# A change to a kernel

A Trainium2 kernel in raw Bass. Each change is traced through the code before it is run; then its result is given, and at the end why.

## The inputs

From the reference program:

~~~python
kernel_name = 'mk_conv_seq_d2_conv_nhwc512_r4_1bac5c'
~~~

The reference program's inputs, by name, type and shape:

~~~text
x: float32 [4, 16, 16, 128]
L0_conv_ln_g: float32 [128]
L0_conv_ln_b: float32 [128]
L0_conv_wq: float32 [128, 128]
L0_conv_bq: float32 [128]
L0_conv_wv: float32 [128, 128]
L0_conv_bv: float32 [128]
L0_conv_dw_w: float32 [128, 1, 7, 7]
L0_conv_dw_b: float32 [128]
L0_conv_pw_w: float32 [2, 128, 1, 1]
L0_conv_mq_w: float32 [128, 128]
L0_conv_mq_b: float32 [128]
L0_conv_mk_w: float32 [128, 128]
L0_conv_mk_b: float32 [128]
L0_conv_mv_w: float32 [128, 128]
L0_conv_mv_b: float32 [128]
L0_conv_mo_w: float32 [128, 128]
L0_conv_mo_b: float32 [128]
L0_conv_mlp_w: float32 [128, 128]
L0_conv_mlp_b: float32 [128]
L1_conv_gn_gamma: float32 [128]
L1_conv_gn_beta: float32 [128]
L1_conv_wq: float32 [128, 128]
L1_conv_bq: float32 [128]
L1_conv_wk: float32 [128, 128]
L1_conv_bk: float32 [128]
L1_conv_wv: float32 [128, 128]
L1_conv_bv: float32 [128]
L1_conv_wo: float32 [128, 128]
L1_conv_bo: float32 [128]
~~~

## The kernel

This version passes the check below. Parts that the changes do not touch are left out, as marked.

~~~python
from contextlib import ExitStack
import concourse.bass as bass
from concourse import mybir
from concourse.alu_op_type import AluOpType as ALU
F32 = mybir.dt.float32
BF16 = mybir.dt.bfloat16
ACT = mybir.ActivationFunctionType
AX = mybir.AxisListType
P = 128
B, H, W, C = 4, 16, 16, 128
HW = H * W
S = HW // P
T = B * S
NH = 8
HD = C // NH
G = 2
PAIRS = NH // 2
KS, R = 7, 2
OH, OW = H // R, W // R
PIX = OH * OW
VW = 2 * HD + 2
LN_EPS, GN_EPS = 1e-5, 1e-6
# ... lines 23 to 32 left out
SHIFTS = sorted(((sy, sx) for sy in SHIFT_1D for sx in SHIFT_1D), key=lambda s: s != (0, 0))
# ... lines 34 to 50 left out
def build(nc, x, early, fold, mid, late, rows, ln_rows, out):
    ctx = ExitStack()
    with ctx:
        def sb(name, shape, dt=F32):
            return ctx.enter_context(nc.sbuf_tensor(name, shape, dt))
# ... lines 56 to 59 left out
        bank = [bank0] + [score[:, j] for j in range(PAIRS)] + [ctx.enter_context(nc.psum_tensor(f"bank{i}", [P, 512], F32)) for i in range(5, 8)]
# ... lines 61 to 65 left out
        ones_row = sb("ones_row", [1, P])
        ones_col = sb("ones_col", [P, 1])
        warm = sb("warm", [P, P], BF16)
        eps = sb("eps", [P, 1])
        scratch = sb("scratch", [P, 4])
        neg_half = sb("neg_half", [P, B])
        def w(name):
            for n, (at, _) in PLACE.items():
                if name in at:
                    return packs[n][:, at[name][0]:at[name][1]]
            raise KeyError(name)
        def r(name):
            i = ROWS.index(name)
            return row[:, i * C:(i + 1) * C]
# ... lines 80 to 87 left out
        colsum = sb("colsum", [1, C])
        q_bias = sb("q_bias", [P, HW])
        m_q = sb("m_q", [P, C])
# ... lines 91 to 97 stand in the diff
        mlp_wg = sb("mlp_wg", [P, C])
        msa_bias = sb("msa_bias", [P, C])
        out_bias = sb("out_bias", [P, C])
# ... lines 101 to 114 left out
        sampled = sb("sampled", [P, B, PIX])
        k_t = sb("k_t", [P, B, PIX])
# ... lines 117 to 119 left out
        s_sub = sb("s_sub", [P, 2, NH, PIX])
# ... lines 121 to 123 left out
        att_t = sb("att_t", [P, 2, P])
        z = sb("z", [P, T, C])
        zst = sb("zst", [P, T, 6])
# ... lines 127 to 137 stand in the diff
        gmean = sb("gmean", [P, B])
        dev2 = sb("dev2", [P, B])
        gve = sb("gve", [P, B])
        grs = sb("grs", [P, B])
        x_gn = sb("x_gn", [P, B, HW])
        q1 = sb("q1", [P, B, HW])
        k1 = sb("k1", [P, B, HW])
        v1 = sb("v1", [P, B, S, C + 1])
        nmax1 = sb("nmax1", [P, T])
        p1 = sb("p1", [P, 2, S, HW])
        p1_t = sb("p1_t", [P, 2, S, S, P])
        rec1 = sb("rec1", [P, T])
        y = sb("y", [P, T, C])
        stages = {
            "loads and constants": """x_in0 x_in1 x_in2 early_in fold_in mid_in late_in rows_in lnrow_in xst_in
# ... lines 153 to 164 stand in the diff
        }
        s = {n: sem(n) for group in stages.values() for n in group.split()}
        block = ctx.enter_context(nc.Block())
# ... lines 168 to 172 left out
        def conv_views(n, g, k):
# ... lines 174 to 177 left out
            dst = bank[5][k * BLK:(k + 1) * BLK, 0:G * PIX].rearrange("p (yb x) -> p yb x", x=OW)[:, G * y0:G * y1, x0:x1_]
# ... lines 179 to 181 left out
            return bank[5 + i % 3]
        ATT_T, MSA = slice(HW, HW + P), slice(HW + P, HW + 2 * P)
        def value_half(copy, eng, e, g, done):
            h = slice(e * PIX, (e + 1) * PIX)
            eng.wait_ge(s["v_mm"], g + 1)
            eng.wait_ge(s["vones_set"], 1)
            copy(v_blk[h, 2 * g:2 * g + 2, :, e * HD:(e + 1) * HD].rearrange("p b j d -> p (b j) d"),
                 bank[0][h, 0:G * PAIRS * HD].rearrange("p (n d) -> p n d", d=HD)).then_inc(done, 1)
        def query_image(b):
            at = HW if b == 1 else 0
            return bank[max(b - 1, 0)][:, at:at + HW]
        def probs_out(copy, eng, b, t):
            eng.wait_ge(s[f"p1t{t}_mm"], b + 1)
            if b >= 2:
                eng.wait_ge(s["av1_mm"], 2 * (b - 2) + t + 1)
# ... lines 197 to 202 stand in the diff
        def _(sp):
            for b in range(G):
                sp.dma_start(x_hw[:, S * b:S * b + S, :], x_hw_dram[:, b]).then_inc(s[f"x_in{b}"], 16)
            sp.dma_start(packs["early"][:, :], early).then_inc(s["early_in"], 16)
            sp.dma_start(row[:, :], rows).then_inc(s["rows_in"], 16)
            sp.dma_start(x_hw[:, halves(1), :].rearrange("p (b s) c -> p b s c", s=S), x_hw_dram[:, G:B]).then_inc(s["x_in2"], 16)
# ... lines 209 to 212 left out
            sp.dma_start(packs["late"][:, :], late).then_inc(s["late_in"], 16)
# ... lines 214 to 216 left out
            for i in (T - 2, T - 1):
                sp.wait_ge(s["y_ok"], i + 1)
                t = i % S
                sp.dma_start(out_dram[:, B - 1, t * C:(t + 1) * C], y[:, i, :]).then_inc(s["y_out"], 16)
            sp.wait_ge(s["y_out"], 16 * (B + 1))
        @block.gpsimd
        def _(pool):
# ... lines 224 to 237 left out
            def norm_affine(h):
# ... lines 239 to 241 left out
                pool.tensor_tensor(x_g[:, t], x_hat[:, t], gb[:, 0:C].unsqueeze(1).to_broadcast([P, 4, C]), ALU.mult).then_inc(s["xg_ok"], 1)
                pool.wait_ge(s["xg_ok"], h + 1)
                pool.tensor_tensor(x_ln[:, t], x_g[:, t], gb[:, C:2 * C].unsqueeze(1).to_broadcast([P, 4, C]), ALU.add).then_inc(s["xln_ok"], 1)
            norm_affine(0)
            pool.wait_ge(s["mid_in"], 16)
            pool.tensor_copy(v_blk[:, :, :, 2 * HD:VW],
                             w("ones_mask").unsqueeze(1).unsqueeze(1).to_broadcast([P, B, PAIRS, 2])).then_inc(s["vones_set"], 1)
            norm_affine(1)
            pool.wait_ge(s["bilin_ok"], G)
            pool.wait_ge(s["msabias_ok"], 1)
            pool.wait_ge(s["xst_in"], 16)
            pool.tensor_tensor(x_res[:, :, :], x_st[:, :, :].rearrange("p b (s c) -> p (b s) c", s=S),
                               msa_bias[:, :].unsqueeze(1).to_broadcast([P, T, C]), ALU.add).then_inc(s["xres_ok"], 1)
            pool.wait_ge(s["k_ok"], 1)
            pool.tensor_tensor(k_blk[:, :, G:B].rearrange("p e b q -> p e (b q)"), k_t[:, G:B].rearrange("p b q -> p (b q)").unsqueeze(1).to_broadcast([P, 2, G * PIX]),
                               w("head_of").unsqueeze(2).to_broadcast([P, 2, G * PIX]), ALU.mult).then_inc(s["kblk_p"], 1)
            pool.wait_ge(s["late_in"], 16)
            pool.tensor_scalar(mlp_wg[:, :], w("mlp_w"), w("ln_g"), None, ALU.mult).then_inc(s["mlpw_ok"], 1)
# ... lines 260 to 270 stand in the diff
                pool.tensor_tensor(grs[:, i], gve[:, i], neg_half[:, i], ALU.pow).then_inc(s["grs_ok"], 1)
            z_scale(0)
            pool.tensor_scalar(wq1g[:, :], w("wq1"), w("gn_gamma"), None, ALU.mult)
            pool.tensor_scalar(wk1g[:, :], w("wk1"), w("gn_gamma"), None, ALU.mult)
# ... lines 275 to 287 stand in the diff
            act.wait_ge(s["consts"], 1)
            act.activation(scratch[:, 0:1], eps[:, :], ACT.Sqrt)
            act.wait_ge(s["aggr"], 4)
            act.activation(sd[:, halves(0)], mv[:, halves(0), 1], ACT.Sqrt, bias=eps[:, 0:1]).then_inc(s["sdev"], 1)
            act.wait_ge(s["qbias_mm"], 1)
            act.copy(q_bias[:, :].rearrange("c (r s n) -> c r s n", r=2, s=S),
                     bank[5][:, 0:C].rearrange("c (r n) -> c r n", r=2).unsqueeze(2).to_broadcast([P, 2, S, C // 2])).then_inc(s["qbias_ok"], 1)
            act.wait_ge(s["aggr"], 8)
            act.activation(sd[:, halves(1)], mv[:, halves(1), 1], ACT.Sqrt, bias=eps[:, 0:1]).then_inc(s["sdev"], 1)
            act.wait_ge(s["shift_ok"], 1)
            for i in range(4, T):
                act.activation(x_hat[:, i], x_hw[:, i], ACT.Identity, scale=rstd[:, i:i + 1],
                               bias=shift[:, i - 4:i - 3]).then_inc(s["hat_a"], 1)
            def phases_out(g):
                act.wait_ge(s["move_a"], g + 1)
                act.copy(q_ph[:, g, 0:2].rearrange("p k n -> p (k n)"), bank[3][:, 0:2 * G * PIX]).then_inc(s["qph_a"], 1)
            def gelu_half(g):
                act.wait_ge(s["conv_mm"], g + 1)
                act.activation(o_act[:, 2 * g:2 * g + 2].rearrange("c b y x -> c y b x"),
                               bank[5][:, 0:G * PIX].rearrange("c (y b x) -> c y b x", b=G, x=OW), ACT.Gelu, bias=w("dw_b")).then_inc(s["gelu_ok"], 1)
# ... lines 308 to 310 left out
            def hats_half(g):
# ... lines 312 to 314 left out
                act.activation(hat_y[:, g].rearrange("p s q -> p (s q)"), abs_y[:, g], ACT.Relu, scale=-1.0, bias=1.0).then_inc(s["hy_ok"], 1)
# ... lines 316 to 320 left out
            act.copy(m_kv[:, :], bank[7][:, 0:2 * C]).then_inc(s["m_kv_ok"], 1)
            tanh_half(0)
            act.wait_ge(s["foldq_mm"], 1)
            act.copy(m_q[:, :], bank[6][:, 0:C]).then_inc(s["m_q_ok"], 1)
            hats_half(0)
            for j, name in enumerate(("mq_b", "mk_b", "mv_b")):
                act.activation(cols[:, j:j + 1], bank[6][:, C + j:C + j + 1], ACT.Identity,
                               bias=w(name)).then_inc(s["cols_ok"], 1)
            act.wait_ge(s["cols_ok"], 3)
            act.wait_ge(s["qh_mm"], 1)
            act.activation(qh[:, 0:512], bank[4][:, :], ACT.Identity, bias=cols[:, 0:1]).then_inc(s["qh_ok"], 1)
            value_half(act.copy, act, 1, 0, s["v_odd"])
            gelu_half(1)
            act.activation(scratch[:, 2:3], eps[:, :], ACT.Exp)
# ... lines 335 to 345 stand in the diff
                act.activation(qh[:, 512:1024], bank[7][:, :], ACT.Identity, bias=cols[:, 0:1]).then_inc(s["qh_ok"], 1)
            def key_out():
                act.wait_ge(s["k_mm"], 2)
                act.activation(k_t[:, G:B, :].rearrange("c b q -> c (b q)"), bank[7][:, 0:G * PIX], ACT.Identity,
                               bias=cols[:, 1:2]).then_inc(s["k_ok"], 1)
            def exp_tile(i):
                act.wait_ge(s["pt_mm"], i + 1)
                if i >= 2:
                    act.wait_ge(s["av_mm"], i - 1)
                act.activation(p_t[:, i % 2].rearrange("p j q -> p (j q)"), tile_bank(i)[:, :], ACT.Exp).then_inc(s["exp_ok"], 1)
            def att_tile(i):
                act.wait_ge(s["attt_mm"], i + 1)
# ... lines 358 to 392 stand in the diff
            gelu_image(3)
            def value_copy(b):
                act.wait_ge(s["v1_mm"], b + 1)
                act.copy(v1[:, b, :, 0:C], bank[1][:, 0:HW].rearrange("p (s c) -> p s c", s=S)).then_inc(s["v1_ok"], 1)
            def exp_image(b):
# ... lines 398 to 400 left out
                for t in range(S):
                    act.activation(p1[:, b % 2, t], bank[5 + b % 2][:, t * HW:(t + 1) * HW], ACT.Exp,
                                   bias=nmax1[:, 2 * b + t:2 * b + t + 1]).then_inc(s["p1_ok"], 1)
# ... lines 404 to 419 left out
        def _(dve):
# ... lines 421 to 457 left out
            scale = (H / R) / 2 * 0.5 * (W - 1)
            def rows_apart(g):
                dve.wait_ge(s["tanh_ok"], g + 1)
                dve.wait_ge(s["mid_in"], 16)
                dve.scalar_tensor_tensor(out=dist_y[:, g], in0=tanh[:, g, 1].unsqueeze(1).to_broadcast([P, S, G * PIX]), scalar=scale,
                                         in1=gy, op0=ALU.mult, op1=ALU.add).then_inc(s["dy_ok"], 1)
            def sample_weights(g):
                dve.scalar_tensor_tensor(out=dist_x[:, g], in0=tanh[:, g, 0], scalar=scale,
                                         in1=gx, op0=ALU.mult, op1=ALU.add).then_inc(s["dx_ok"], 1)
                dve.wait_ge(s["dx_ok"], g + 1)
                dve.tensor_scalar(falling_x[:, g], dist_x[:, g], -1.0, 1.0, ALU.mult, ALU.add).then_inc(s["fx_ok"], 1)
                dve.wait_ge(s["fx_ok"], g + 1)
                dve.scalar_tensor_tensor(out=hat_x[:, g], in0=dist_x[:, g], scalar=1.0,
                                         in1=falling_x[:, g], op0=ALU.add, op1=ALU.min).then_inc(s["hx_ok"], 1)
            def bilinear(g):
                dve.wait_ge(s["hx_ok"], g + 1)
                dve.wait_ge(s["hy_ok"], g + 1)
                dve.scalar_tensor_tensor(out=bilin[:, g], in0=hat_x[:, g].unsqueeze(1).to_broadcast([P, S, G * PIX]), scalar=0.0,
                                         in1=hat_y[:, g], op0=ALU.max, op1=ALU.mult).then_inc(s["bilin_ok"], 1)
            def sample_out(g):
                dve.wait_ge(s["interp_mm"], g + 1)
                dve.tensor_copy(sampled[:, 2 * g:2 * g + 2, :].rearrange("p b t -> p (b t)"), bank[0][:, 0:G * PIX]).then_inc(s["sampled_ok"], 1)
# ... lines 480 to 489 left out
            value_half(dve.tensor_copy, dve, 0, 0, s["v_even"])
            scores = score[:, :, 0:2 * PIX].rearrange("p j (e q) -> p j e q", q=PIX)
            def max_tile(i):
                dve.wait_ge(s["s_mm"], PAIRS * (i + 1))
                dve.tensor_reduce(smax[:, i % 2].rearrange("p (j e) -> p j e", e=2), scores, AX.X, ALU.max).then_inc(s["smax_ok"], 1)
            def shift_tile(i):
                dve.wait_ge(s["smax_ok"], i + 1)
                if i >= 2:
                    dve.wait_ge(s["pt_mm"], i - 1)
                dve.tensor_tensor(s_sub[:, i % 2].rearrange("p (j e) q -> p j e q", e=2), scores,
                                  smax[:, i % 2].rearrange("p (j e) -> p j e", e=2).unsqueeze(3).to_broadcast([P, PAIRS, 2, PIX]),
                                  ALU.subtract).then_inc(s["ssub_ok"], 1)
            def av(i):
                return tile_bank(i)[:, 0:PAIRS * VW].rearrange("p (j d) -> p j d", d=VW)
            def recip_tile(i):
                dve.wait_ge(s["av_mm"], i + 1)
                dve.reciprocal(recip[:, i % 2].rearrange("p (j e) -> p j e", e=2), av(i)[:, :, 2 * HD:VW]).then_inc(s["recip_ok"], 1)
            def norm_tile(i):
                dve.wait_ge(s["recip_ok"], i + 1)
                if i >= 2:
                    dve.wait_ge(s["attt_mm"], i - 1)
                dve.tensor_tensor(att[:, i % 2].rearrange("p (j e d) -> p j e d", j=PAIRS, e=2),
                                  av(i)[:, :, 0:2 * HD].rearrange("p j (e d) -> p j e d", e=2),
                                  recip[:, i % 2].rearrange("p (j e) -> p j e", e=2).unsqueeze(3).to_broadcast([P, PAIRS, 2, HD]),
                                  ALU.mult).then_inc(s["att_ok"], 1)
            def z_tile(i):
                dve.wait_ge(s["msa_mm"], i + 1)
                dve.wait_ge(s["xres_ok"], 1)
                dve.tensor_tensor(z[:, i], tile_bank(i)[:, MSA], x_res[:, i], ALU.add).then_inc(s["z_ok"], 1)
            def z_stats(i):
                dve.wait_ge(s["z_ok"], i + 1)
                dve.bn_stats(zst[:, i], z[:, i]).then_inc(s["zst_ok"], 1)
            def z_aggr(i):
                dve.wait_ge(s["zst_ok"], i + 1)
                dve.bn_aggr(zmv[:, i], zst[:, i]).then_inc(s["zmv_ok"], 1)
            def z_var(b):
                dve.wait_ge(s["zmv_ok"], 2 * b + 2)
                dve.tensor_scalar(zve[:, 2 * b:2 * b + 2], zmv[:, 2 * b:2 * b + 2, 1], LN_EPS, None, ALU.add).then_inc(s["zve_ok"], 1)
            def zhat_image(b):
# ... lines 529 to 567 stand in the diff
            def gn_aggr(b):
                dve.wait_ge(s["gst_ok"], b + 1)
                dve.bn_aggr(gmv[:, b], gst[:, b]).then_inc(s["gmv_ok"], 1)
            def gn_square(n):
                dve.wait_ge(s["dev_mm"], n + 1)
                for b in GN_SETS[n]:
                    dve.tensor_scalar(dev2[:, b:b + 1], bank[0][:, b:b + 1], bank[0][:, b:b + 1], None, ALU.mult).then_inc(s["dev2_ok"], 1)
# ... lines 575 to 582 stand in the diff
                dve.wait_ge(s["grs_ok"], n + 1)
                dve.tensor_scalar(x_gn[:, b], x1_t[:, b], gmean[:, b:b + 1], grs[:, b:b + 1],
# ... lines 585 to 591 stand in the diff
                t = slice(2 * b, 2 * b + 2)
                dve.wait_ge(s["s1_mm"], b + 1)
                dve.tensor_reduce(nmax1[:, t], bank[5 + b % 2][:, :].rearrange("p (t m) -> p t m", t=2), AX.X, ALU.max,
                                  negate=True).then_inc(s["nmax1_ok"], 1)
            def finish_tile(b, t):
                i = 2 * b + t
                dve.wait_ge(s["x1res_ok"], b + 1)
                dve.wait_ge(s["av1_mm"], i + 1 if b >= 2 else 2 * b + 2)
                dve.reciprocal(rec1[:, i:i + 1], av_bank(b, t)[:, t * HW + C:t * HW + C + 1]).then_inc(s["rec1_ok"], 1)
                dve.wait_ge(s["rec1_ok"], i + 1)
                dve.scalar_tensor_tensor(out=y[:, i], in0=av_bank(b, t)[:, t * HW:t * HW + C], scalar=rec1[:, i:i + 1], in1=x1_res[:, i],
                                         op0=ALU.mult, op1=ALU.add).then_inc(s["y_ok"], 1)
# ... lines 604 to 656 stand in the diff
            max_image(1)
            project_out(2)
            finish_image(0)
            max_image(2)
            project_out(3)
# ... lines 662 to 669 left out
        def _(pe):
            def mm(o, l, r_, start=True, stop=True, **k):
                return pe.matmul(o, l, r_, start=start, stop=stop, **k)
            def keep_warm(n, at=4):
                for _ in range(n):
                    mm(bank[at][:, :], warm[:, :], warm[:, :].unsqueeze(1).to_broadcast([P, 4, P]))
# ... lines 676 to 696 left out
            def conv_half(g, first, last):
# ... lines 698 to 739 left out
            def query_half(h):
# ... lines 741 to 744 left out
                mm(bank[(4, 7)[h]][:, :], m_q[:, :], x_ln[:, halves(h), :].rearrange("p t c -> p (t c)")).then_inc(s["qh_mm"], 1)
            def coord_half(g):
                pe.wait_ge(s["gelu_ok"], g + 1)
                if g == 1:
                    pe.wait_ge(s["v_even"], 1)
                    pe.wait_ge(s["v_odd"], 1)
                for d in range(2):
                    m = mm(bank[(1, 0)[g]][:, d * G * PIX:(d + 1) * G * PIX], w("pw")[:, 1 - d:2 - d].to_broadcast([P, P]),
                           o_act[:, 2 * g:2 * g + 2].rearrange("c b y x -> c (b y x)"))
                m.then_inc(s["coord_mm"], 1)
            def residual_bias():
# ... lines 756 to 770 stand in the diff
                    for t in range(S):
                        for e in range(2):
                            m = mm(bank[0][e * PIX:(e + 1) * PIX, b * PIX:(b + 1) * PIX], bilin[:, g, t, b * PIX:(b + 1) * PIX],
                                   x_hw[:, 2 * (G * g + b) + t].rearrange("p (t e) -> p t e", e=2)[:, :, e],
                                   start=(t == 0), stop=(t == S - 1))
                m.then_inc(s["interp_mm"], 1)
            def key_half(g):
                pe.wait_ge(s["sampled_ok"], g + 1)
                pe.wait_ge(s["m_kv_ok"], 1)
                if g == 1:
                    pe.wait_ge(s["qh_ok"], 2)
                mm(bank[7][:, 0:G * PIX], m_kv[:, 0:C], sampled[:, 2 * g:2 * g + 2, :].rearrange("p b t -> p (b t)")).then_inc(s["k_mm"], 1)
                for b in range(G):
                    for e in range(2):
                        m = mm(bank[0][e * PIX:(e + 1) * PIX, b * PIX:(b + 1) * PIX], sampled[:, G * g + b],
                               m_kv[:, C:2 * C].rearrange("p (j e d) -> p j e d", j=PAIRS, e=2)[:, :, e])
                m.then_inc(s["v_mm"], 1)
            def score_tile(i):
                b = i // S
                pe.wait_ge(s["kblk_ok" if b < G else "kblk_p"], 1)
                if i % 4 == 0:
                    pe.wait_ge(s["qh_ok"], i // 4 + 1)
                if i >= 1:
                    pe.wait_ge(s["ssub_ok"], i)
                for j in range(PAIRS):
                    h = slice(j * 2 * HD, (j + 1) * 2 * HD)
                    mm(bank[1 + j][:, 0:2 * PIX], qh[h, i * P:(i + 1) * P], k_blk[h, :, b],
                       tile_position=(j * 2 * HD, 0)).then_inc(s["s_mm"], 1)
            def transpose_scores(i):
                pe.wait_ge(s["ssub_ok"], i + 1)
# ... lines 801 to 807 stand in the diff
                    pe.wait_ge(s["z_ok"], i - 2)
                for j in range(PAIRS):
                    m = pe.transpose(tile_bank(i)[:, j * P:(j + 1) * P],
                                     s_sub[:, i % 2, 2 * j:2 * j + 2].rearrange("p h q -> p (h q)"), w("ident"))
                m.then_inc(s["pt_mm"], 1)
            def value_tile(i):
                b = i // S
                pe.wait_ge(s["exp_ok"], i + 1)
                pe.wait_ge(s["v_even"], b // G + 1)
                pe.wait_ge(s["v_odd"], b // G + 1)
                for j in range(PAIRS):
                    m = mm(tile_bank(i)[:, j * VW:(j + 1) * VW], p_t[:, i % 2, j], v_blk[:, b, j])
                m.then_inc(s["av_mm"], 1)
            def att_transpose(i):
                pe.wait_ge(s["att_ok"], i + 1)
                pe.transpose(tile_bank(i)[:, ATT_T], att[:, i % 2], w("ident")).then_inc(s["attt_mm"], 1)
            def out_project(i):
                pe.wait_ge(s["attt_ok"], i + 1)
                mm(tile_bank(i)[:, MSA], att_t[:, i % 2], w("mo_w")).then_inc(s["msa_mm"], 1)
            def z_transpose(b):
                pe.wait_ge(s["z_ok"], 2 * b + 2)
# ... lines 829 to 839 left out
                m.then_inc(s["zt_mm"], 1)
            def mlp_image(b):
                pe.wait_ge(s["zt_ok"], b + 1)
                pe.wait_ge(s["mlpw_ok"], 1)
                if b < 2:
                    pe.wait_ge(s["ssub_ok"], T)
                else:
                    pe.wait_ge(s["z_ok"], T - 3 + b)
                mm(bank[3 + b][:, 0:HW], mlp_wg[:, :], z_t[:, 2 * b:2 * b + 2, :].rearrange("c s q -> c (s q)")).then_inc(s["mlp_mm"], 1)
            N = len(SHIFTS)
            conv_half(0, 0, 6)
            move_half(1)
            conv_half(0, 6, N)
            fold_keys()
            coord_half(0)
            conv_half(1, 0, 5)
            query_half(0)
# ... lines 857 to 902 stand in the diff
                if b < 2:
                    pe.wait_ge(s["x1res_ok"], b + 1)
                else:
                    pe.wait_ge(s["k1_ok"], b - 1)
                mm(bank[3 + b % 2][:, 0:HW], wq1g[:, :], x_gn[:, b])
# ... lines 908 to 914 stand in the diff
                    m = mm(bank[1][:, t * C:(t + 1) * C], x_gn[:, b, t * P:(t + 1) * P], w_vog[:, :])
                m.then_inc(s["v1_mm"], 1)
            def score_image(b):
                pe.wait_ge(s["q1_ok"], b + 1)
                pe.wait_ge(s["k1_ok"], b + 1)
                if b < 2:
                    pe.wait_ge(s["x1res_ok"], b + 3)
                else:
                    pe.wait_ge(s["p1_ok"], 2 * (b - 1))
                for t in range(S):
                    m = mm(bank[5 + b % 2][:, t * HW:(t + 1) * HW], q1[:, b, t * P:(t + 1) * P], k1[:, b])
                m.then_inc(s["s1_mm"], 1)
            def transpose_tile(b, t):
                pe.wait_ge(s["p1_ok"], 2 * b + t + 1)
                if b >= 1:
                    pe.wait_ge(s[f"p1t{t}_ok"], b)
# ... lines 931 to 937 stand in the diff
            def transpose_image(b):
                for t in range(S):
                    transpose_tile(b, t)
            def value_rows(b, t):
                pe.wait_ge(s["v1_ok"], b + 1)
# ... lines 943 to 949 stand in the diff
                    pe.wait_ge(s["k1_ok"], 3 + t)
                elif b == 2:
                    pe.wait_ge(s["v1_ok"], B)
                for j in range(S):
                    m = mm(av_bank(b, t)[:, t * HW:t * HW + C + 1], p1_t[:, b % 2, t, j], v1[:, b, j], start=(j == 0), stop=(j == S - 1))
                m.then_inc(s["av1_mm"], 1)
# ... lines 956 to 996 stand in the diff
            score_image(1)
            transpose_image(0)
# ... lines 999 to 1069 left out
~~~

## The check

Each version is built for the chip and then run in the instruction-level simulator with its race detector on. The run must end, and the outputs must be finite and agree with the reference within bounds. A version can fail by a data race, a semaphore race, a deadlock, NaN or inf, wrong values, a read of memory that it has not written, or a refusal by the build. The simulator fills memory that was never written with NaN and refuses most reads of bytes that still belong to an earlier tile. The race detector takes semaphore waits and drains, with what follows from them, as order. Queue order serves between TensorE's matmuls and transposes, except in the row-tile case below; on another engine it does not order a compute instruction's write after an earlier compute instruction's read, whatever the distance. It also counts as data races, when nothing orders them, two engines on one PSUM bank and 32-partition quadrant, reads included; two matmuls from different row tiles of one tiling mode into one bank and quadrant; and two Pool instructions in which different Q7 cores both read or both write the same 16 partitions, the cores being counted from each operand's start partition. A wait on an engine's compute instruction covers its earlier compute instructions. Most reads of SBUF or PSUM bytes last written under another tensor's name are refused, padding included.

## Change 1, to the kernel above

~~~diff
--- before.py
+++ after.py
@@ -91,7 +91,8 @@
         m_kv = sb("m_kv", [P, 2 * C])
         w_vo = sb("w_vo", [P, C])
         cols = sb("cols", [P, 3])
-        cols1 = sb("cols1", [P, 3])
+        cols1 = sb("cols1", [P, 2])
+        mlp_col = sb("mlp_col", [P, 1])
         wq1g = sb("wq1g", [P, C])
         wk1g = sb("wk1g", [P, C])
         w_vog = sb("w_vog", [P, C])
@@ -127,11 +128,11 @@
         zmv = sb("zmv", [P, T, 2])
         zve = sb("zve", [P, T])
         zrs = sb("zrs", [P, T])
+        z_shift = sb("z_shift", [P, T])
         z_hat = sb("z_hat", [P, T, C])
         z_t = sb("z_t", [P, T, P])
         gel_t = sb("gel_t", [P, B, HW])
         x1_t = sb("x1_t", [P, B, HW])
-        z_res = sb("z_res", [P, T, C])
         x1_res = sb("x1_res", [P, T, C])
         gst = sb("gst", [P, B, 6])
         gmv = sb("gmv", [P, B, 2])
@@ -153,12 +154,12 @@
                 warm_set ones_set consts vones_set v1ones_set""",
             "norm of x": "stats aggr sdev rstd_ok shift_ok hat_ok hat_a xg_ok xln_ok",
             "folded weights": """colsum_mm colsum_ok qbias_mm qbias_ok foldq_mm m_q_ok cols_ok foldkv_mm m_kv_ok
-                fold1_mm w_vo_ok cols1_ok outbias_mm outbias_ok msabias_mm msabias_ok mlpw_ok gamma_ok""",
+                fold1_mm w_vo_ok cols1_ok outbias_mm outbias_ok msabias_mm msabias_ok mlpcol_ok mlpw_ok gamma_ok""",
             "convolution": """q_mm q_out wd_ok move_a move_v qph_a qph_v conv_mm gelu_ok""",
             "sampling": "coord_mm tanh_ok dx_ok dy_ok fx_ok ay_ok hx_ok hy_ok bilin_ok interp_mm sampled_ok",
             "queries, keys, values": "qh_mm qh_ok k_mm k_ok kblk_ok kblk_p v_mm v_even v_odd",
             "attention": """s_mm smax_ok ssub_ok pt_mm exp_ok av_mm recip_ok att_ok attt_mm attt_ok msa_mm xres_ok z_ok""",
-            "norm of z and MLP": "zst_ok zmv_ok zve_ok zrs_ok zhat_ok zt_mm zt_ok mlp_mm gel_ok zres_ok x1t_ok gelt_mm x1res_ok",
+            "norm of z and MLP": "zst_ok zmv_ok zve_ok zrs_ok zshift_ok zhat_ok zt_mm zt_ok mlp_mm gel_ok x1t_ok x1rows_mm x1res_ok",
             "group norm": "gst_ok gmv_ok dev_mm dev2_ok gvar_mm gve_ok gmean_ok grs_ok xgn_ok",
             "second attention": """qk_mm q1_ok k1_ok v1_mm v1_ok s1_mm nmax1_ok p1_ok p1t0_mm p1t1_mm p1t0_ok p1t1_ok
                 av1_mm rec1_ok y_ok y_out""",
@@ -197,6 +198,8 @@
             copy(p1_t[:, b % 2, t].rearrange("p j q -> p (j q)"), bank[(2, 0)[t]][:, 0:HW]).then_inc(s[f"p1t{t}_ok"], 1)
         def av_bank(b, t):
             return bank[{(2, 1): 1, (3, 0): 3, (3, 1): 4}.get((b, t), 7)]
+        def gn_bank(n):
+            return bank[(1, 7)[n]]
         def zt_bank(b):
             return bank[2 if b % 2 == 0 else 7]
         @block.sync
@@ -260,11 +263,6 @@
             def z_scale(b):
                 pool.wait_ge(s["zve_ok"], b + 1)
                 pool.tensor_tensor(zrs[:, 2 * b:2 * b + 2], zve[:, 2 * b:2 * b + 2], neg_half[:, 0:2], ALU.pow).then_inc(s["zrs_ok"], 1)
-            def residual(b):
-                pool.wait_ge(s["z_ok"], 2 * b + 2)
-                pool.wait_ge(s["outbias_ok"], 1)
-                pool.tensor_tensor(z_res[:, 2 * b:2 * b + 2, :], z[:, 2 * b:2 * b + 2, :],
-                                   out_bias[:, :].unsqueeze(1).to_broadcast([P, S, C]), ALU.add).then_inc(s["zres_ok"], 1)
             def gn_pow(n):
                 i = slice(GN_SETS[n].start, GN_SETS[n].stop)
                 pool.wait_ge(s["gve_ok"], n + 1)
@@ -275,13 +273,9 @@
             pool.wait_ge(s["w_vo_ok"], 1)
             pool.tensor_scalar(w_vog[:, :], w_vo[:, :], w("gn_gamma"), None, ALU.mult).then_inc(s["gamma_ok"], 1)
             z_scale(1)
-            residual(0)
-            residual(1)
             z_scale(2)
             z_scale(3)
             gn_pow(0)
-            residual(2)
-            residual(3)
             gn_pow(1)
         @block.scalar
         def _(act):
@@ -335,11 +329,12 @@
             tanh_half(1)
             act.wait_ge(s["msabias_mm"], 1)
             act.copy(msa_bias[:, :], bank[6][:, 0:C]).then_inc(s["msabias_ok"], 1)
+            act.activation(mlp_col[:, :], bank[6][:, C:C + 1], ACT.Identity, bias=w("mlp_b")).then_inc(s["mlpcol_ok"], 1)
             hats_half(1)
             def fold_out():
                 act.wait_ge(s["fold1_mm"], 1)
                 act.copy(w_vo[:, :], bank[0][:, 0:C]).then_inc(s["w_vo_ok"], 1)
-                for j, name in enumerate(("bq1", "bk1", "mlp_b")):
+                for j, name in enumerate(("bq1", "bk1")):
                     act.activation(cols1[:, j:j + 1], bank[0][:, C + j:C + j + 1], ACT.Identity, bias=w(name)).then_inc(s["cols1_ok"], 1)
             def query_out():
                 act.wait_ge(s["qh_mm"], 2)
@@ -358,35 +353,47 @@
                 if i >= 2:
                     act.wait_ge(s["msa_mm"], i - 1)
                 act.copy(att_t[:, i % 2], tile_bank(i)[:, ATT_T]).then_inc(s["attt_ok"], 1)
+            def zhat_image(b):
+                act.wait_ge(s["zshift_ok"], b + 1)
+                for i in (2 * b, 2 * b + 1):
+                    act.activation(z_hat[:, i], z[:, i], ACT.Identity, scale=zrs[:, i:i + 1], bias=z_shift[:, i:i + 1]).then_inc(s["zhat_ok"], 1)
             def zt_image(b):
                 act.wait_ge(s["zt_mm"], b + 1)
                 act.copy(z_t[:, 2 * b:2 * b + 2, :].rearrange("c s q -> c (s q)"), zt_bank(b)[:, 0:HW]).then_inc(s["zt_ok"], 1)
             def gelu_image(b):
                 act.wait_ge(s["mlp_mm"], b + 1)
-                act.activation(gel_t[:, b], bank[3 + b][:, 0:HW], ACT.Gelu, bias=cols1[:, 2:3]).then_inc(s["gel_ok"], 1)
-            for i in range(T - 1):
-                if i >= 2:
-                    att_tile(i - 2)
-                exp_tile(i)
-                if i == 0:
-                    query_out()
-                if i == 1:
-                    key_out()
-                    value_half(act.copy, act, 1, 1, s["v_odd"])
-                if i == 3:
-                    fold_out()
+                act.activation(gel_t[:, b], bank[3 + b][:, 0:HW], ACT.Gelu, bias=mlp_col[:, :]).then_inc(s["gel_ok"], 1)
+            exp_tile(0)
+            query_out()
+            exp_tile(1)
+            exp_tile(2)
+            att_tile(0)
+            key_out()
+            value_half(act.copy, act, 1, 1, s["v_odd"])
+            exp_tile(3)
+            att_tile(1)
+            exp_tile(4)
+            att_tile(2)
+            exp_tile(5)
+            att_tile(3)
+            exp_tile(6)
+            att_tile(4)
+            zhat_image(0)
+            exp_tile(7)
+            att_tile(5)
+            act.activation(scratch[:, 3:4], eps[:, :], ACT.Gelu)
+            zhat_image(1)
+            zt_image(0)
+            att_tile(6)
+            act.wait_ge(s["mlpcol_ok"], 1)
+            gelu_image(0)
+            zt_image(1)
+            att_tile(7)
+            gelu_image(1)
+            fold_out()
+            zhat_image(2)
             act.wait_ge(s["outbias_mm"], 1)
             act.copy(out_bias[:, :], bank[0][:, 0:C]).then_inc(s["outbias_ok"], 1)
-            exp_tile(T - 1)
-            att_tile(T - 3)
-            zt_image(0)
-            act.activation(scratch[:, 3:4], eps[:, :], ACT.Gelu)
-            zt_image(1)
-            att_tile(T - 2)
-            act.wait_ge(s["cols1_ok"], 3)
-            gelu_image(0)
-            gelu_image(1)
-            att_tile(T - 1)
             zt_image(2)
             gelu_image(2)
             zt_image(3)
@@ -529,39 +536,18 @@
                 dve.wait_ge(s["zrs_ok"], b + 1)
                 for i in (2 * b, 2 * b + 1):
                     dve.tensor_scalar(z_hat[:, i], z[:, i], zmv[:, i, 0:1], zrs[:, i:i + 1], ALU.subtract, ALU.mult).then_inc(s["zhat_ok"], 1)
+            def z_offset(b):
+                dve.wait_ge(s["zrs_ok"], b + 1)
+                dve.scalar_tensor_tensor(out=z_shift[:, 2 * b:2 * b + 2], in0=zmv[:, 2 * b:2 * b + 2, 0], scalar=-1.0, in1=zrs[:, 2 * b:2 * b + 2],
+                                         op0=ALU.mult, op1=ALU.mult).then_inc(s["zshift_ok"], 1)
             def x1_image(b):
                 dve.wait_ge(s["gel_ok"], b + 1)
                 dve.tensor_tensor(x1_t[:, b], gel_t[:, b], zt_bank(b)[:, HW:2 * HW], ALU.add).then_inc(s["x1t_ok"], 1)
             def x1_residual(b):
-                dve.wait_ge(s["gelt_mm"], b + 1)
-                dve.wait_ge(s["zres_ok"], b + 1)
+                dve.wait_ge(s["x1rows_mm"], b + 1)
+                dve.wait_ge(s["outbias_ok"], 1)
                 dve.tensor_tensor(x1_res[:, 2 * b:2 * b + 2], bank[3 + b][:, HW:2 * HW].rearrange("p (s c) -> p s c", s=S),
-                                  z_res[:, 2 * b:2 * b + 2], ALU.add).then_inc(s["x1res_ok"], 1)
-            max_tile(0)
-            shift_tile(0)
-            rows_apart(1)
-            for i in range(T - 1):
-                if i >= 2:
-                    recip_tile(i - 2)
-                    norm_tile(i - 2)
-                if i >= 3:
-                    z_tile(i - 3)
-                max_tile(i + 1)
-                if i >= 3:
-                    z_stats(i - 3)
-                shift_tile(i + 1)
-                if i == 0:
-                    sample_weights(1)
-                    bilinear(1)
-                    sample_out(1)
-                if i >= 3:
-                    z_aggr(i - 3)
-                if i == 1:
-                    value_half(dve.tensor_copy, dve, 0, 1, s["v_even"])
-                if i >= 4 and i % 2 == 0:
-                    z_var((i - 4) // 2)
-                if i >= 5 and i % 2 == 1:
-                    zhat_image((i - 5) // 2)
+                                  out_bias[:, :].unsqueeze(1).to_broadcast([P, S, C]), ALU.add).then_inc(s["x1res_ok"], 1)
             def gn_stats(b):
                 dve.wait_ge(s["x1t_ok"], b + 1)
                 dve.bn_stats(gst[:, b], x1_t[:, b]).then_inc(s["gst_ok"], 1)
@@ -575,8 +561,8 @@
             def gn_var(n):
                 i = slice(GN_SETS[n].start, GN_SETS[n].stop)
                 dve.wait_ge(s["gvar_mm"], n + 1)
-                dve.tensor_scalar(gve[:, i], bank[0][:, B + i.start:B + i.stop], GN_EPS, None, ALU.add).then_inc(s["gve_ok"], 1)
-                dve.tensor_copy(gmean[:, i], bank[0][:, 2 * B + i.start:2 * B + i.stop]).then_inc(s["gmean_ok"], 1)
+                dve.tensor_scalar(gve[:, i], gn_bank(n)[:, B + i.start:B + i.stop], GN_EPS, None, ALU.add).then_inc(s["gve_ok"], 1)
+                dve.tensor_copy(gmean[:, i], gn_bank(n)[:, i]).then_inc(s["gmean_ok"], 1)
             def norm_image(b):
                 n = b // 2
                 dve.wait_ge(s["gmean_ok"], n + 1)
@@ -585,7 +571,7 @@
                                   ALU.subtract, ALU.mult).then_inc(s["xgn_ok"], 1)
             def project_out(b):
                 dve.wait_ge(s["qk_mm"], b + 1)
-                dve.wait_ge(s["cols1_ok"], 3)
+                dve.wait_ge(s["cols1_ok"], 2)
                 dve.tensor_scalar(q1[:, b], bank[3 + b % 2][:, 0:HW], cols1[:, 0:1], C ** -0.5, ALU.add, ALU.mult).then_inc(s["q1_ok"], 1)
                 dve.tensor_scalar(k1[:, b], bank[3 + b % 2][:, HW:2 * HW], cols1[:, 1:2], None, ALU.add).then_inc(s["k1_ok"], 1)
             def max_image(b):
@@ -604,53 +590,99 @@
             def finish_image(b):
                 for t in range(S):
                     finish_tile(b, t)
-            recip_tile(T - 3)
-            norm_tile(T - 3)
-            z_tile(T - 4)
-            z_stats(T - 4)
-            z_aggr(T - 4)
-            recip_tile(T - 2)
-            norm_tile(T - 2)
-            z_tile(T - 3)
-            zhat_image(1)
-            z_stats(T - 3)
-            recip_tile(T - 1)
-            norm_tile(T - 1)
-            z_aggr(T - 3)
+            max_tile(0)
+            shift_tile(0)
+            max_tile(1)
+            shift_tile(1)
+            rows_apart(1)
+            sample_weights(1)
+            bilinear(1)
+            max_tile(2)
+            shift_tile(2)
+            recip_tile(0)
+            norm_tile(0)
+            sample_out(1)
+            max_tile(3)
+            shift_tile(3)
+            recip_tile(1)
+            z_tile(0)
+            norm_tile(1)
+            value_half(dve.tensor_copy, dve, 0, 1, s["v_even"])
+            max_tile(4)
+            z_stats(0)
+            shift_tile(4)
+            z_tile(1)
+            recip_tile(2)
+            z_aggr(0)
+            norm_tile(2)
+            max_tile(5)
+            z_stats(1)
+            shift_tile(5)
+            z_tile(2)
+            recip_tile(3)
+            z_aggr(1)
+            norm_tile(3)
+            z_var(0)
+            max_tile(6)
+            z_stats(2)
+            shift_tile(6)
+            z_tile(3)
+            recip_tile(4)
+            z_aggr(2)
+            norm_tile(4)
+            z_offset(0)
+            max_tile(7)
+            z_stats(3)
+            shift_tile(7)
+            z_tile(4)
+            recip_tile(5)
+            z_aggr(3)
+            norm_tile(5)
+            z_var(1)
+            z_stats(4)
+            z_tile(5)
+            recip_tile(6)
+            z_aggr(4)
+            norm_tile(6)
+            z_stats(5)
+            z_offset(1)
+            z_aggr(5)
+            recip_tile(7)
             z_var(2)
+            norm_tile(7)
+            z_tile(6)
+            z_stats(6)
             x1_image(0)
-            z_tile(T - 2)
+            z_offset(2)
+            gn_stats(0)
             x1_image(1)
-            gn_stats(0)
+            gn_aggr(0)
             gn_stats(1)
-            z_tile(T - 1)
-            gn_aggr(0)
+            z_tile(7)
             gn_aggr(1)
-            z_stats(T - 2)
-            z_stats(T - 1)
-            z_aggr(T - 2)
-            z_aggr(T - 1)
+            z_stats(7)
+            z_aggr(6)
+            gn_square(0)
+            z_aggr(7)
             z_var(3)
-            gn_square(0)
-            zhat_image(2)
             x1_residual(0)
             gn_var(0)
+            x1_image(2)
             zhat_image(3)
             norm_image(0)
             norm_image(1)
+            gn_stats(2)
             x1_residual(1)
-            x1_image(2)
-            gn_stats(2)
-            project_out(0)
-            x1_residual(2)
             x1_image(3)
             gn_stats(3)
             gn_aggr(2)
             gn_aggr(3)
+            x1_residual(2)
+            gn_square(1)
+            project_out(0)
+            gn_var(1)
+            project_out(1)
             x1_residual(3)
-            gn_square(1)
-            project_out(1)
-            gn_var(1)
             max_image(0)
             norm_image(2)
             norm_image(3)
@@ -756,15 +788,17 @@
                 pe.wait_ge(s["cols_ok"], 3)
                 pe.wait_ge(s["mid_in"], 16)
                 mm(bank[6][:, 0:C], cols[:, 2:3].to_broadcast([P, P]), w("mo_w"), stop=False)
-                mm(bank[6][:, 0:C], ones_row[:, :], r("mo_b"), start=False).then_inc(s["msabias_mm"], 1)
+                mm(bank[6][:, 0:C], ones_row[:, :], r("mo_b"), start=False)
+                pe.wait_ge(s["late_in"], 16)
+                mm(bank[6][:, C:C + 1], w("mlp_w"), w("ln_b")).then_inc(s["msabias_mm"], 1)
             def fold_second():
                 pe.wait_ge(s["late_in"], 16)
                 pe.wait_ge(s["v_even"], G)
                 pe.wait_ge(s["v_odd"], G)
                 mm(bank[0][:, 0:C], w("wv1T"), w("wo1"))
                 mm(bank[0][:, C:C + 1], w("wq1"), w("gn_beta"))
-                mm(bank[0][:, C + 1:C + 2], w("wk1"), w("gn_beta"))
-                mm(bank[0][:, C + 2:C + 3], w("mlp_w"), w("ln_b")).then_inc(s["fold1_mm"], 1)
+                m = mm(bank[0][:, C + 1:C + 2], w("wk1"), w("gn_beta"))
+                m.then_inc(s["fold1_mm"], 1)
             def sample_half(g):
                 pe.wait_ge(s["bilin_ok"], g + 1)
                 for b in range(G):
@@ -801,7 +835,7 @@
                 if i == 0:
                     pe.wait_ge(s["gelu_ok"], G)
                 if i == 1:
-                    pe.wait_ge(s["msabias_ok"], 1)
+                    pe.wait_ge(s["mlpcol_ok"], 1)
                 if i == 2:
                     pe.wait_ge(s["k_ok"], 1)
                 if i >= 3:
@@ -857,46 +891,64 @@
             sample_half(0)
             conv_half(1, 5, 8)
             key_half(0)
-            conv_half(1, 8, N)
+            conv_half(1, 8, 12)
             score_tile(0)
+            conv_half(1, 12, N)
+            residual_bias()
             coord_half(1)
-            residual_bias()
+            score_tile(1)
             query_half(1)
-            for i in range(T - 1):
-                score_tile(i + 1)
-                transpose_scores(i)
-                if i >= 2:
-                    att_transpose(i - 2)
-                if i >= 1:
-                    value_tile(i - 1)
-                if i >= 2:
-                    out_project(i - 2)
-                if i == 0:
-                    sample_half(1)
-                if i == 1:
-                    key_half(1)
-                if i == 2:
-                    fold_second()
-            def gelu_transpose(b):
-                pe.wait_ge(s["gel_ok"], b + 1)
+            transpose_scores(0)
+            score_tile(2)
+            transpose_scores(1)
+            value_tile(0)
+            sample_half(1)
+            score_tile(3)
+            transpose_scores(2)
+            att_transpose(0)
+            value_tile(1)
+            out_project(0)
+            key_half(1)
+            transpose_scores(3)
+            score_tile(4)
+            att_transpose(1)
+            value_tile(2)
+            out_project(1)
+            score_tile(5)
+            transpose_scores(4)
+            att_transpose(2)
+            value_tile(3)
+            out_project(2)
+            score_tile(6)
+            transpose_scores(5)
+            att_transpose(3)
+            value_tile(4)
+            out_project(3)
+            score_tile(7)
+            transpose_scores(6)
+            att_transpose(4)
+            value_tile(5)
+            out_project(4)
+            def x1_transpose(b):
+                pe.wait_ge(s["x1t_ok"], b + 1)
                 for t in range(S):
-                    m = pe.transpose(bank[3 + b][:, HW + t * P:HW + (t + 1) * P], gel_t[:, b, t * P:(t + 1) * P], w("ident"))
-                m.then_inc(s["gelt_mm"], 1)
+                    m = pe.transpose(bank[3 + b][:, HW + t * P:HW + (t + 1) * P], x1_t[:, b, t * P:(t + 1) * P], w("ident"))
+                m.then_inc(s["x1rows_mm"], 1)
             def gn_mean(n):
                 i = slice(GN_SETS[n].start, GN_SETS[n].stop)
                 pe.wait_ge(s["gmv_ok"], i.stop)
                 if n == 0:
                     pe.wait_ge(s["outbias_ok"], 1)
+                    pe.wait_ge(s["ssub_ok"], T)
                 else:
-                    pe.wait_ge(s["gmean_ok"], n)
+                    pe.wait_ge(s["x1t_ok"], B)
                 mm(bank[0][:, i], w("group_rest"), gmv[:, i, 0]).then_inc(s["dev_mm"], 1)
+                mm(gn_bank(n)[:, i], w("group_mean"), gmv[:, i, 0])
+                mm(gn_bank(n)[:, B + i.start:B + i.stop], w("group_mean"), gmv[:, i, 1], stop=False)
             def gn_spread(n):
                 i = slice(GN_SETS[n].start, GN_SETS[n].stop)
-                variance = bank[0][:, B + i.start:B + i.stop]
                 pe.wait_ge(s["dev2_ok"], i.stop)
-                mm(variance, w("group_mean"), gmv[:, i, 1], stop=False)
-                mm(variance, w("group_mean"), dev2[:, i], start=False)
-                mm(bank[0][:, 2 * B + i.start:2 * B + i.stop], w("group_mean"), gmv[:, i, 0]).then_inc(s["gvar_mm"], 1)
+                mm(gn_bank(n)[:, B + i.start:B + i.stop], w("group_mean"), dev2[:, i], start=False).then_inc(s["gvar_mm"], 1)
             def project_qk(b):
                 pe.wait_ge(s["xgn_ok"], b + 1)
                 pe.wait_ge(s["gamma_ok"], 1)
@@ -908,7 +960,7 @@
                 mm(bank[3 + b % 2][:, HW:2 * HW], wk1g[:, :], x_gn[:, b]).then_inc(s["qk_mm"], 1)
             def project_v(b):
                 if b == 0:
-                    pe.wait_ge(s["z_ok"], T)
+                    pe.wait_ge(s["gmean_ok"], 1)
                 else:
                     pe.wait_ge(s["v1_ok"], b)
                 for t in range(S):
@@ -931,7 +983,7 @@
                 elif t == 0:
                     pe.wait_ge(s["x1t_ok"], 3)
                 else:
-                    pe.wait_ge(s["gmean_ok"], 2)
+                    pe.wait_ge(s["dev2_ok"], B)
                 for j in range(S):
                     m = pe.transpose(bank[(2, 0)[t]][:, j * P:(j + 1) * P], p1[:, b % 2, t, j * P:(j + 1) * P], w("ident"))
                 m.then_inc(s[f"p1t{t}_mm"], 1)
@@ -943,7 +995,7 @@
                 pe.wait_ge(s["v1ones_set"], 1)
                 pe.wait_ge(s[f"p1t{t}_ok"], b + 1)
                 if (b, t) == (0, 0):
-                    pe.wait_ge(s["x1t_ok"], B)
+                    pe.wait_ge(s["gmean_ok"], 2)
                 elif t == 0 and b < 3:
                     pe.wait_ge(s["y_ok"], 2 * b)
                 elif b == 3:
@@ -956,41 +1008,43 @@
             def value_image(b):
                 for t in range(S):
                     value_rows(b, t)
-            pe.wait_ge(s["w_vo_ok"], 1)
-            pe.wait_ge(s["cols1_ok"], 3)
-            mm(bank[0][:, 0:C], w("bv1").to_broadcast([P, P]), w("wo1"), stop=False)
-            mm(bank[0][:, 0:C], w("gn_beta").to_broadcast([P, P]), w_vo[:, :], start=False, stop=False)
-            mm(bank[0][:, 0:C], ones_row[:, :], r("bo1"), start=False).then_inc(s["outbias_mm"], 1)
-            transpose_scores(T - 1)
-            att_transpose(T - 3)
-            value_tile(T - 2)
-            out_project(T - 3)
+            def output_bias():
+                pe.wait_ge(s["w_vo_ok"], 1)
+                pe.wait_ge(s["cols1_ok"], 2)
+                mm(bank[0][:, 0:C], w("bv1").to_broadcast([P, P]), w("wo1"), stop=False)
+                mm(bank[0][:, 0:C], w("gn_beta").to_broadcast([P, P]), w_vo[:, :], start=False, stop=False)
+                mm(bank[0][:, 0:C], ones_row[:, :], r("bo1"), start=False).then_inc(s["outbias_mm"], 1)
+            transpose_scores(7)
+            att_transpose(5)
+            value_tile(6)
+            out_project(5)
             z_transpose(0)
-            value_tile(T - 1)
+            value_tile(7)
+            att_transpose(6)
             z_transpose(1)
-            att_transpose(T - 2)
             mlp_image(0)
+            out_project(6)
+            att_transpose(7)
             mlp_image(1)
-            out_project(T - 2)
-            att_transpose(T - 1)
+            fold_second()
+            out_project(7)
             keep_warm(2, 1)
-            out_project(T - 1)
-            gelu_transpose(0)
-            gelu_transpose(1)
+            output_bias()
+            x1_transpose(0)
+            x1_transpose(1)
             keep_warm(2, 1)
+            z_transpose(2)
             gn_mean(0)
-            keep_warm(2, 1)
+            mlp_image(2)
             gn_spread(0)
-            z_transpose(2)
             z_transpose(3)
-            mlp_image(2)
+            mlp_image(3)
             project_qk(0)
-            mlp_image(3)
-            gelu_transpose(2)
             project_v(0)
-            gelu_transpose(3)
+            x1_transpose(2)
             project_qk(1)
             gn_mean(1)
+            x1_transpose(3)
             score_image(0)
             gn_spread(1)
             project_v(1)
~~~

### Trace

1. The hunks in order.
 - Buffers: `cols1` shrinks to 2 columns. `mlp_col` and `z_shift` are new, and `z_res` goes.
 - Semaphores: `mlpcol_ok`, `zshift_ok` and `x1rows_mm` appear. `zres_ok` and `gelt_mm` go.
 - `gn_bank(n)` is bank 1 or 7.
 - Pool: `residual` is removed.
 - ACT: `mlp_col` is taken from bank 6. New `zhat_image`. The tile loop is unrolled in a new order, with `key_out()` after `exp_tile(2)` and `att_tile(0)`.
 - DVE: new `z_offset`. `x1_residual` adds `out_bias`. Group-norm reads move to `gn_bank`. The loop is unrolled.
 - PE: `residual_bias` gains a `late_in` wait and an N=1 matmul. `fold_second` loses one matmul. `transpose_scores(1)` waits on `mlpcol_ok`. The tile loop is unrolled, with `key_half(1)` after `out_project(0)`. `x1_transpose`, `gn_mean`, `gn_spread`, `output_bias` and several waits change.

2. `mlp_col`. `mm(bank[6][:, C:C + 1], w("mlp_w"), w("ln_b"))` follows `late_in >= 16` and increments `msabias_mm`. ACT waits for `msabias_mm >= 1`, copies columns 0:C, then writes `mlp_col` with bias `w("mlp_b")`. The start flag clears written-bits over bank 6, but the 0:C group was already closed, and clearing bits leaves data alone, as the Trainium skill's PSUM page states. Does bank 6 get overwritten too early? `transpose_scores(1)` writes it after `mlpcol_ok >= 1`. Closed by that wait. The earlier readers of bank 6 (`m_q`, then `cols`) are covered by `cols_ok >= 3`.

3. PE prologue order. It now reads `conv_half(1, 8, 12)`, `score_tile(0)`, `conv_half(1, 12, N)`, `residual_bias()`, `coord_half(1)`, `score_tile(1)`, `query_half(1)`. The convolution accumulates in bank 5; `score_tile(0)` writes banks 1 to 4, one bank for each row tile. `score_tile(0)` waits for `kblk_ok` and `qh_ok >= 1`, fed by `key_half(0)` and `query_half(0)`, both earlier in the queue. `score_tile(1)` waits for `ssub_ok >= 1`, which DVE supplies with `shift_tile(0)`. No cycle so far. The interior of `conv_half` is left out.

4. First trips of the unrolled loop on PE.
 - `transpose_scores(0)`: `ssub_ok >= 1`, `gelu_ok >= 2`. ACT runs `gelu_half(1)` early. `pt_mm` becomes 1.
 - `score_tile(2)`: `ssub_ok >= 2`. DVE runs `shift_tile(1)` before `rows_apart(1)`. Met.
 - `transpose_scores(1)`: `pt_mm` becomes 2.
 - `value_tile(0)`: `exp_ok >= 1`, from ACT's `exp_tile(0)`.
 - `sample_half(1)`: `bilin_ok >= 2`. DVE reaches `bilinear(1)` before `max_tile(2)`, and its `hy_ok` input comes from ACT's `hats_half(1)`, ahead of the exps. Met.
 - `score_tile(3)`: `ssub_ok >= 3`. `shift_tile(2)` needs `pt_mm >= 1`. Met.

5. Next on PE is `transpose_scores(2)`. Its waits include `if i == 2:` then `pe.wait_ge(s["k_ok"], 1)`, an unchanged line. Who raises `k_ok`? The printed increment is in `key_out`: `act.wait_ge(s["k_mm"], 2)`, then the write of `k_t[:, G:B, :]` with `.then_inc(s["k_ok"], 1)`. The second `k_mm` increment comes from `key_half(1)`.

6. Where is `key_half(1)` in the PE stream? Before the change the loop ran it at the end of trip `i == 1`, and `transpose_scores(2)` came in trip 2, so the wait could be met. Now the order is `transpose_scores(2)`, `att_transpose(0)`, `value_tile(1)`, `out_project(0)`, `key_half(1)`. PE waits in its own program at `transpose_scores(2)` and never issues `key_half(1)`. `k_mm` stays at 1.

7. Could an omitted line raise `k_ok` for the first half of the keys? Pool does `pool.wait_ge(s["k_ok"], 1)` and then reads `k_t[:, G:B]`. If 1 meant the first half, that read would be unordered with `key_out`'s write of the same bytes, and the version before would have raced. So value 1 means `key_out` has run, and nothing else can supply it.

8. A second edge on ACT: its order is `exp_tile(0)`, `query_out`, `exp_tile(1)`, `exp_tile(2)`, `att_tile(0)`, `key_out`. `exp_tile(2)` waits for `pt_mm >= 3`, which is `transpose_scores(2)`. So ACT too sits before `key_out` waiting on the instruction that waits for `key_out`. The old loop had `key_out` after `exp_tile(1)`. DVE then stops: `shift_tile(3)` is possible with `pt_mm >= 2`, while `recip_tile(1)` waits for `av_mm >= 2`, which `value_tile(1)` never delivers. Every engine drains into a wait.

9. Does a race come before that point? The accesses traced before the stall are those of steps 2 to 4. `sample_half(1)` writes bank 0 after `bilin_ok >= 2`, which follows ACT's tanh read of bank 0; `coord_half(1)` waits for `v_even` and `v_odd`. `value_tile(0)` overwrites bank 5 after `exp_ok >= 1`. Nothing open is printed there.

10. Later places, briefly. `gn_mean(0)` opens the variance group in bank 1 and `gn_spread(0)` closes it, with only `mlp_image(2)` in bank 5 between. For n = 1 in bank 7, the work between is `x1_transpose(3)` in bank 6 and `score_image(0)` in bank 5. The bits survive both times. `project_v(0)` waits for `gmean_ok >= 1` before reusing bank 1. ACT's `zhat_image` follows `zshift_ok`, which follows `zrs_ok`. The run does not reach these.

11. Weighing: the cycle PE `transpose_scores(2)` → `k_ok` → ACT `key_out` → `k_mm` 2 → PE `key_half(1)` lies in fixed queue order and holds on every schedule. The forecast is a deadlock at tile 2, with nothing earlier seen to fail.

Verdict before the run: it deadlocks (chance of passing: 3 in 100).

### Result

The version deadlocked.

~~~text
DeadlockException: Deadlock detected!
simulate(): machine quiescent with 27 timeline(s) still parked — deadlock:
  core 0 I-105: parked on SemWait { wait: SyncWait { sync_type: semaphore, id: 166, ant_name: Some("k_ok"), wait_mode: sem_ge_imm, wait_value: Some(1), wait_reg: None }, receive_overhead_ns: 35 }
  core 0 I-184: parked on SemWait { wait: SyncWait { sync_type: semaphore, id: 175, ant_name: Some("pt_mm"), wait_mode: sem_ge_imm, wait_value: Some(3), wait_reg: None }, receive_overhead_ns: 4 }
  core 0 I-409: parked on SemWait { wait: SyncWait { sync_type: semaphore, id: 177, ant_name: Some("av_mm"), wait_mode: sem_ge_imm, wait_value: Some(2), wait_reg: None }, receive_overhead_ns: 7 }
  core 0 I-63: parked on SemWait { wait: SyncWait { sync_type: semaphore, id: 221, ant_name: Some("y_ok"), wait_mode: sem_ge_imm, wait_value: Some(2), wait_reg: None }, receive_overhead_ns: 0 }
[cut]
~~~

## Trying a fix

Steps 5, 6 and 8: the `k_ok` 1 and `pt_mm` 3 waits are that cycle; `av_mm` 2 and `y_ok` 2 follow. The message is cut. `key_half(1)` and `key_out` must precede tile 2 in bank 7. Likewise Pool's `w_vo_ok` wait must follow `z_scale(1)`, which `fold_out` now needs.

~~~diff
--- before.py
+++ after.py
@@ -271,7 +271,7 @@
             pool.tensor_scalar(wq1g[:, :], w("wq1"), w("gn_gamma"), None, ALU.mult)
             pool.tensor_scalar(wk1g[:, :], w("wk1"), w("gn_gamma"), None, ALU.mult)
+            z_scale(1)
             pool.wait_ge(s["w_vo_ok"], 1)
             pool.tensor_scalar(w_vog[:, :], w_vo[:, :], w("gn_gamma"), None, ALU.mult).then_inc(s["gamma_ok"], 1)
-            z_scale(1)
             z_scale(2)
             z_scale(3)
@@ -367,8 +367,8 @@
             query_out()
             exp_tile(1)
+            key_out()
+            value_half(act.copy, act, 1, 1, s["v_odd"])
             exp_tile(2)
             att_tile(0)
-            key_out()
-            value_half(act.copy, act, 1, 1, s["v_odd"])
             exp_tile(3)
             att_tile(1)
@@ -905,9 +905,9 @@
             sample_half(1)
             score_tile(3)
+            key_half(1)
             transpose_scores(2)
             att_transpose(0)
             value_tile(1)
             out_project(0)
-            key_half(1)
             transpose_scores(3)
             score_tile(4)
~~~

`key_half(1)` needs `sampled_ok` 2, which DVE reaches after `value_tile(0)`, and `qh_ok` 2 from `query_out`; `key_out` then frees bank 7. The hidden second cycle, `z_scale(1)` behind `w_vo_ok`, `fold_out` behind `zhat_image(1)`, `z_offset(1)` behind `zrs_ok` 2, is opened too. `z_scale(2)` may stay, since `zhat_image(2)` follows `fold_out`. The left-out waits of `z_transpose` are the main remaining risk; passing is more likely than not. Chance of passing: 77 in 100.

The patched version passed the check.

The run confirms that the three moves together leave no cycle and that no fault behind them fails the check; it was not on a chip. The Pool hunk was not tested alone. The patch cures the fault and gives up the new places of `key_half(1)` and `key_out()`. The try says of the printed message that the "`k_ok` 1 and `pt_mm` 3 waits are that cycle": I-105, numbered between SP's and ACT's waits, is likely Pool's `k_ok` wait, which only follows. PE's `k_ok` wait, which the cycle needs, would then be in the part that is cut.

## Why change 1 failed

A wait can be met only if its producer does not stand behind it on the same queue, or behind a wait that depends on it on another. The rule comes from the code: each engine's program stops at its wait, so a chip would hang too.

Bank 7 holds first the second keys and then tile 2. The old trip order put the keys first, and that alone kept the unchanged guard satisfiable.

Pool's wait for `w_vo_ok` falls under the same rule. It was harmless while `fold_out()` ran after `exp_tile(3)` and DVE alone wrote `z_hat`.

The trace in hindsight. The forecast was right. Steps 5, 6 and 8 decided it. Step 7 inferred `k_ok`'s only source past left-out lines; the parked `k_ok` wait agrees.

Step 10 passed over a second cycle, through Pool's `w_vo_ok` wait before `z_scale(1)`, which was never run by itself.

To carry over. When the order of work on any queue changes, trace every wait, inside a helper or not and also where the diff leaves it alone, to its producer and check on each engine's queue that the producer does not stand behind that wait or anything depending on it; continue past the first cycle, since moving `fold_out()` made another.
